# A change to a kernel

A Trainium2 kernel in raw Bass. Each change is traced through the code before it is run; then its result is given, and at the end why.

## The inputs

The reference program's inputs, by name, type and shape:

~~~text
x: float32 [4, 256, 128]
ctx_768: float32 [4, 512, 96]
g_xattn: float32 [2]
g_ffn: float32 [2]
L0_xattn_Wq: float32 [128, 128]
L0_xattn_bq: float32 [128]
L0_xattn_Wk: float32 [96, 128]
L0_xattn_bk: float32 [128]
L0_xattn_Wv: float32 [96, 128]
L0_xattn_bv: float32 [128]
L0_ffn_w_gate: float32 [352, 128]
L0_ffn_w_up: float32 [352, 128]
L0_ffn_w_down: float32 [128, 352]
L1_xattn_Wq: float32 [128, 128]
L1_xattn_bq: float32 [128]
L1_xattn_Wk: float32 [96, 128]
L1_xattn_bk: float32 [128]
L1_xattn_Wv: float32 [96, 128]
L1_xattn_bv: float32 [128]
L1_xattn_W1: float32 [128, 256]
L1_xattn_b1: float32 [256]
L1_xattn_W2: float32 [256, 128]
L1_xattn_b2: float32 [128]
L1_ffn_Wr: float32 [128, 8]
L1_ffn_W1: float32 [8, 128, 512]
L1_ffn_b1: float32 [8, 512]
L1_ffn_W2: float32 [8, 512, 128]
L1_ffn_b2: float32 [8, 128]
~~~

## The kernel

This version passes the check below. Parts that the changes do not touch are left out, as marked.

~~~python
from contextlib import ExitStack
import concourse.bass as bass
from concourse import mybir
ALU = mybir.AluOpType
ACT = mybir.ActivationFunctionType
AX_X = mybir.AxisListType.X
F32 = mybir.dt.float32
BF16 = mybir.dt.bfloat16
I32 = mybir.dt.int32
U32 = mybir.dt.uint32
P = 128
B, LQ, D = 4, 256, 128
LK, DT = 512, 96
NT = LQ // P
NC = LK // P
H, DH = 16, 8
HG, NG = 4, 4
FI = 352
QB = 16
E, F = 8, 512
T = B * LQ
TILES = T // P + E - 1
RING = 5
FC = F // P
REGION = T
EPS = 1e-5
Q_PARTS = [2, 1, 0, 1, 0, 0]
K_PARTS = [0, 1, 2, 0, 1, 0]
STACK = len(Q_PARTS) * DH
FILL = 112
# ... lines 31 to 38 stand in the diff
        (1.5, "w_norm"), (5.5, "s0"), (10.5, "w_magic"), (7.5, "v0"), (7.5, "pT0"), (11, "w_add"), (11, "pv0"),
        (14, "w_sub"), (13.5, "k1"), (13, "s1"), (14.5, "w_out"), (18, "k1_rest"), (17.5, "v1"), (15.5, "pT1"),
        (17.5, "k1_mid"), (17.5, "pv1"), (18, "w_turn"), (21.5, "k1_last"), (29.5, "k1_store")],
    "B": [
        (19.5, "b_stat"), (22, "b_ln"), (23, "xq_amax"), (23, "xq_inv"), (25, "xq_exp"), (25, "xq_magic"),
        (25, "xq_add"), (25, "xq_sub"), (28, "xqT"), (27.5, "b12"), (30, "gate0"), (32, "up0"), (35, "gate1"),
        (32.5, "hq_amax0"), (32.5, "hq_inv0"), (36, "up1"), (35.5, "hq_exp0"), (35.5, "hq_magic0"),
        (35.5, "hq_add0"), (35.5, "hq_sub0"), (38, "hq_amax1"), (38, "hq_inv1"), (41, "hq_exp1"), (41, "hq_magic1"),
        (41, "hq_add1"), (41.9, "hq_sub1"), (45, "hqT0"), (47, "down0"), (49, "hqT1"), (51, "down1"),
        (52.5, "c_stat"), (54, "c_ln"), (56, "cT"), (57, "q1"), (57, "q1_rest"), (59, "q1_mid"), (61, "q1_last"),
        (62.5, "q1_store")],
    "C": [
# ... lines 51 to 64 left out
        (132.5, "d_ln"), (135.5, "dT"), (137.5, "logit"), (137.5, "equal"), (137.5, "prefer"), (137.5, "first"),
        (137.5, "choose"), (138.5, "route"), (138.5, "gate"), (141, "rank"), (139.5, "dest")],
}
START = {"A": [0, 26, 58, 90], "B": [0, 32, 64, 96], "C": [0, 32, 64, 96]}
def in_order():
    steps = [(START[c][b] + s, i, b, n) for c in CHAINS for i, (s, n) in enumerate(CHAINS[c]) for b in range(B)]
    return [(b, n) for _, _, b, n in sorted(steps)]
ORDER = in_order()
def walk(shares):
    for b, name in ORDER:
        if name in shares:
            shares[name](b)
class Steps:
    def __init__(self, sem, names):
        self.sem, self.names, self.made = sem, names, 0
        self.at = {n: i + 1 for i, n in enumerate(names)}
        assert len(self.at) == len(names)
    def step(self, b, name):
        self.made += 1
        assert self.made == b * len(self.names) + self.at[name], (b, name, self.made)
        return self.sem, 1
    def after(self, b, name):
        return self.sem, b * len(self.names) + self.at[name]
# ... lines 88 to 93 left out
A_PE = ["ctxT", "k0", "aT", "q0"] + [f"{n}{t}" for t in range(NT) for n in ("s", "pT", "pv")]
A_ACT = ["ctxT", "k0", "a_ln0", "a_ln1", "aT", "q0"] + [f"{n}{t}" for t in range(NT) for n in ("p", "pT")]
# ... lines 96 to 101 left out
B_PE = ["xqT", "gate0", "up0", "gate1", "up1", "hqT0", "down0", "hqT1", "down1", "cT", "q1"]
B_ACT = ["xqT", "th0", "th1", "hqT0", "hqT1", "c_ln0", "c_ln1", "cT", "q1", "q1a"]
# ... lines 104 to 107 left out
SCORES = [f"s{g}_{i}" for g in range(NG) for i in range(8)]
GROUPS = [f"g{g}" for g in range(NG)]
SPLITS = [f"n{g}_{x}" for g in range(NG) for x in "arbc"]
UNITS = [f"e{g}_{i}" for g in range(NG) for i in range(8)]
T_PE = ["oT0", "oT1", "outT", "w1", "w2", "dT", "logit", "rank"]
T_DVE = (["orc0", "o0", "orc1", "o1", "x3"] + ln_names("d")
         + ["lmx", "leq", "lrank", "lfirst", "onehot", "lsub", "lsum", "pmax", "gate", "pos", "pick", "dest", "desti",
            "count"])
T_ACT = ["outT", "h0", "h1", "d_ln0", "d_ln1", "dT", "lexp"]
T_POOL = root_names("d") + ["tokens"]
def flamingo_kernel(nc, a):
    out = a["out"]
    with ExitStack() as ctx:
        def sb(name, shape, dt=F32):
            return ctx.enter_context(nc.sbuf_tensor(name, shape, dt))
        def pb(name, shape, dt=F32):
            return ctx.enter_context(nc.psum_tensor(name, shape, dt))
        def sem(name):
# ... lines 126 to 133 stand in the diff
        onesb = sb("onesb", [P, P], BF16)
        below = sb("below", [P, P], BF16)
        ones_rows = sb("ones_rows", [3, LK], BF16)
# ... lines 137 to 143 stand in the diff
        gains = sb("gains", [P, 4])
        wq0 = sb("wq0", [P, P])
        wk0 = sb("wk0", [DT + 1, P])
        wv0 = sb("wv0", [DT + 1, P])
# ... lines 148 to 161 left out
        w1s = sb("w1s", [P, RING * F])
# ... lines 163 to 168 left out
        x_in = sb("x_in", [P, B * LQ])
        ctxT = sb("ctxT", [DT + 1, LK])
# ... lines 171 to 175 left out
        v_all = sb("v_all", [P, B * NC * D])
# ... lines 177 to 195 left out
        x1_all = sb("x1_all", [P, B * LQ])
# ... lines 197 to 205 left out
        xqT = sb("xqT", [P, LQ])
# ... lines 207 to 215 left out
        qs = sb("qs", [ROWS, NG * HG * LQ], BF16)
        ks = sb("ks", [ROWS, NG * HG * LK], BF16)
        b_rows = ks[0:3, 0:E * (F + D)]
        nmx = sb("nmx", [P, NG * NT * HG])
        nmr = sb("nmr", [P, 2 * NG * NT * HG])
        nmp = sb("nmp", [P, NG * NT * 3 * HG], BF16)
        nmT = sb("nmT", [3 * HG, NG * LQ], BF16)
# ... lines 223 to 236 left out
        ou = sb("ou", [P, NG * LQ])
# ... lines 238 to 242 left out
        pay = sb("pay", [P, NT * PAY])
# ... lines 244 to 255 left out
        dest = sb("dest", [P, NT])
        desti = sb("desti", [P, NT], I32)
# ... lines 258 to 264 left out
        t_exp = sb("t_exp", [P, TILES])
        t_off = sb("t_off", [P, TILES])
        t_used = sb("t_used", [P, TILES])
        t_row = sb("t_row", [P, TILES])
# ... lines 269 to 275 stand in the diff
        ehT = pT[:, o + RING * P:o + RING * (P + F)]
# ... lines 277 to 285 stand in the diff
        psB = pb("psB", [P, 2 * 512])
        psC = pb("psC", [P, 512])
        psD = pb("psD", [P, 512])
        psG = pb("psG", [P, 512])
        psX = pb("psX", [P, 512])
        ape, aact = Steps(sem("a_pe"), A_PE), Steps(sem("a_act"), A_ACT)
# ... lines 292 to 306 left out
        tdve, tpool = Steps(sem("tail_dve"), T_DVE), Steps(sem("tail_pool"), T_POOL)
# ... lines 308 to 311 left out
        g_loaded, b_rows_loaded = sem("g_loaded"), sem("b_rows_loaded")
        ones_done, consts = sem("ones_done"), sem("consts")
        kp_stored, qp_stored = sem("kp_stored"), sem("qp_stored")
        qk_loaded = [sem(f"qk_loaded{g}") for g in range(NG)]
# ... lines 316 to 330 stand in the diff
        w1_slot_loaded = [sem(f"w1_slot_loaded{u}") for u in range(RING)]
        bias_dve2, b1_ready = sem("tile_bias_dve"), sem("tile_bias_ready")
        def r3(ap, n):
            return ap.rearrange("p (n i) -> p n i", n=n)
        def wide(ap, n):
            m = ap.shape[1]
            return ap.rearrange("p (m o) -> p m o", o=1).broadcast_to([ap.shape[0], m, n])
        def stacked(x, g, w, first=0, last=ROWS):
            return x[first:last, g * HG * w:(g + 1) * HG * w]
        block = ctx.enter_context(nc.Block())
        def load_ctx(sp, b):
            sp.dma_start(r3(ctx_in[:, :], NC), a["ctx_768"][b].rearrange("(c p) d -> p c d", p=P)
                         ).then_inc(ctx_loaded, 16)
        def store_parts(sp, b, dram, parts, w, stored):
            n, o = len(Q_PARTS), 0
            for k in range(3):
                sp.dma_start(dram[(b * n + o) * P:(b * n + o + 3 - k) * P, :].rearrange("(s p) m -> p s m", p=P),
                             parts[k]).then_inc(stored, 16)
                o += 3 - k
        def load_parts(sp, b, dst, dram, g, w):
# ... lines 351 to 371 stand in the diff
                if len(src.shape) == 1:
                    src = src.rearrange("(a d) -> a d", a=1) if dst.shape[0] == 1 else src.rearrange("(d a) -> d a", a=1)
                sp.dma_start(dst, src).then_inc(loaded, 16)
            load_ctx(sp, 0)
            load(wk0[0:DT, :], a["L0_xattn_Wk"], wk_loaded)
            load(wk0[DT:DT + 1, :], a["L0_xattn_bk"], wk_loaded)
            load(bq[:, 0:1], a["L0_xattn_bq"], wq_loaded)
            load(wv0[0:DT, :], a["L0_xattn_Wv"], wv_loaded)
            load(wv0[DT:DT + 1, :], a["L0_xattn_bv"], wv_loaded)
            sp.wait_ge(pad_ready, 1)
            for w, col in ((a["L0_ffn_w_gate"], 0), (a["L0_ffn_w_up"], FI)):
                r = 0
                while r < FI:
                    n = min(FI - r, P - (col + r) % P)
                    q, j = (col + r) % P, (col + r) // P
                    load(qw_in[q:q + n, j * D:(j + 1) * D], w[r:r + n, :], qw_loaded)
                    r += n
            load(qw_in[:, 6 * D:NQW], a["L0_ffn_w_down"], qw_loaded)
            load(gains[:, 0:2], a["g_xattn"].partition_broadcast(P), g_loaded)
            load(gains[:, 2:4], a["g_ffn"].partition_broadcast(P), g_loaded)
            load(wk1_in[0:DT, :], a["L1_xattn_Wk"], w1_loaded)
            load(wk1_in[DT:DT + 1, :], a["L1_xattn_bk"], w1_loaded)
            load(wq1_in, a["L1_xattn_Wq"], w1_loaded)
            load(bq1_in, a["L1_xattn_bq"], w1_loaded)
            load(wv1[0:DT, :], a["L1_xattn_Wv"], wv_loaded)
            load(wv1[DT:DT + 1, :], a["L1_xattn_bv"], wv_loaded)
            sp.wait_ge(*ape.after(0, "ctxT"))
            load_ctx(sp, 1)
            load(b12[:, 0:F], a["L1_ffn_b1"], b12_loaded)
            load(b12[:, F:F + D], a["L1_ffn_b2"], b12_loaded)
            load(r3(x_in[:, LQ:B * LQ], (B - 1) * NT), a["x"][1:B].rearrange("b (t p) d -> p (b t) d", p=P),
                 x_rest_loaded)
            load(ff_w1[:, :], a["L1_xattn_W1"], w_loaded)
            load(ff_b1[:, 0:1], a["L1_xattn_b1"][0:P], w_loaded)
            load(ff_b1[:, 1:2], a["L1_xattn_b1"][P:2 * P], w_loaded)
            load(ff_w2[:, :, :], a["L1_xattn_W2"].rearrange("(c p) d -> p c d", p=P), w_loaded)
            load(ff_b2[:, :], a["L1_xattn_b2"].partition_broadcast(P), w_loaded)
            load(wr[:, :], a["L1_ffn_Wr"], w_loaded)
            sp.wait_ge(ones_done, 1)
            sp.wait_ge(stacks_cleared, 2)
            sp.dma_start(r3(ks[FILL:ROWS, :], H),
                         ones_rows[:, :].rearrange("s (o m) -> s o m", o=1).broadcast_to([3, H, LK])
                         ).then_inc(ks_ones, 16)
            sp.dma_start(w2e[:, :].rearrange("p (e c d) -> p (e c) d", e=E, d=D),
                         a["L1_ffn_W2"].rearrange("e (c p) d -> p (e c) d", p=P)).then_inc(ew_loaded, 16)
            def ctxT(b):
                if 0 < b < B - 1:
                    sp.wait_ge(*ape.after(b, "ctxT"))
                    load_ctx(sp, b + 1)
            def k1_store(b):
                sp.wait_ge(*k1_parts.after(b, "k1c"))
                p = r3(k1p[:, :], 3)
                store_parts(sp, b, k_parts, (p, p[:, 0:2, :], p[:, 0:1, :]), LK, kp_stored)
            def q1_store(b):
                sp.wait_ge(*q1_parts.after(b, "q1c"))
                p = r3(q1p[:, :], 3)
                store_parts(sp, b, q_parts, (p, p[:, 1:3, :], p[:, 2:3, :]), LQ, qp_stored)
            def load_group(g):
                def f(b):
                    if g == 0:
                        sp.wait_ge(kp_stored, 48 * (b + 1))
                    if b:
                        sp.wait_ge(*scoresT.after(b - 1, f"e{g}_7"))
                    load_parts(sp, b, ks, k_parts, g, LK)
                    if g == 0:
                        sp.wait_ge(qp_stored, 48 * (b + 1))
                    load_parts(sp, b, qs, q_parts, g, LQ)
                return f
            def n_move(g):
                def f(b):
                    sp.wait_ge(*copied.after(b, f"g{g}"))
                    sp.dma_start(stacked(qs, g, LQ, FILL, ROWS),
                                 nmT[:, g * LQ:(g + 1) * LQ]).then_inc(nm_loaded[g], 16)
                return f
            def experts_in(b):
                if b == 0:
# ... lines 448 to 463 stand in the diff
            return nc.tensor.matmul(o, l, r, start=start, stop=stop, **k)
        def mm4(o, l, r, start=True, stop=True):
            for j in range(4):
                last = nc.tensor.matmul(o[32 * j:32 * j + 32, :], l[:, 32 * j:32 * j + 32], r, start=start, stop=stop,
# ... lines 468 to 473 left out
        def pe_steps(pe):
            s = {}
            def step(name):
                return lambda f: s.__setitem__(name, f)
            @step("ctxT")
            def _(b):
# ... lines 480 to 485 left out
                last.then_inc(*ape.step(b, "ctxT"))
            @step("k0")
            def _(b):
# ... lines 489 to 491 left out
                pe.wait_ge(*aact.after(b, "ctxT"))
                mm4(psD[:, :], wk0[:, :], ctxT[:, :]).then_inc(*ape.step(b, "k0"))
            @step("k1")
            def _(b):
# ... lines 496 to 498 left out
                mm4(psX[:, :], wk1[:, :], ctxT[:, :]).then_inc(*kv_pe.step(b, "k1"))
            for name, w in (("v0", wv0), ("v1", wv1)):
                @step(name)
                def _(b, name=name, w=w):
# ... lines 503 to 508 left out
                    for c in range(NC):
                        last = mm4(psX[:, c * D:(c + 1) * D], ctxT[:, c * P:(c + 1) * P], w[:, :])
                    last.then_inc(*kv_pe.step(b, name))
            @step("aT")
            def _(b):
                pe.wait_ge(*aact.after(b, "k0"))
                pe.wait_ge(*aact.after(b, "a_ln1"))
                transposes(psD, ln_a, NT).then_inc(*ape.step(b, "aT"))
            @step("q0")
            def _(b):
                if b == 0:
                    pe.wait_ge(wq_loaded, 32)
                pe.wait_ge(*aact.after(b, "aT"))
                mm4(psD[:, 0:LQ], wq0[:, :], lnT[:, :]).then_inc(*ape.step(b, "q0"))
            for t in range(NT):
                @step(f"s{t}")
                def _(b, t=t):
                    pe.wait_ge(*(aact.after(b, "q0") if t == 0 else adve.after(b, "x10")))
# ... lines 527 to 551 left out
            @step("xqT")
            def _(b):
# ... lines 554 to 556 left out
                transposes(psG, xq, NT).then_inc(*bpe.step(b, "xqT"))
            for t in range(NT):
                @step(f"gate{t}")
                def _(b, t=t):
                    if b == 0 and t == 0:
                        pe.wait_ge(set_act, 3)
                    pe.wait_ge(*(bact.after(b, "xqT") if t == 0 else bdve.after(b, "h0")))
                    mm4(psG[:, 0:FI], xqT[:, t * P:(t + 1) * P], guT[:, 0:FI]).then_inc(*bpe.step(b, f"gate{t}"))
                @step(f"up{t}")
                def _(b, t=t):
                    pe.wait_ge(*bdve.after(b, f"u{t}"))
                    mm4(psG[:, 0:FI], xqT[:, t * P:(t + 1) * P], guT[:, FI:2 * FI]).then_inc(*bpe.step(b, f"up{t}"))
# ... lines 569 to 584 left out
            @step("cT")
            def _(b):
                pe.wait_ge(*bact.after(b, "c_ln1"))
                transposes(psG, ln_c, NT).then_inc(*bpe.step(b, "cT"))
            @step("q1")
            def _(b):
                pe.wait_ge(*bact.after(b, "cT"))
                mm4(psG[:, 0:LQ], wq1[:, :], ln_cT[:, :]).then_inc(*bpe.step(b, "q1"))
            for g in range(NG):
# ... lines 594 to 643 left out
                def _(b, g=g):
# ... lines 645 to 647 left out
                    if g < NG - 1:
                        pe.wait_ge(*copied.after(b, f"g{g + 1}"))
                    elif b < B - 1:
# ... lines 651 to 660 left out
            for t in range(NT):
                @step(f"oT{t}")
                def _(b, t=t):
                    if t:
                        pe.wait_ge(*tdve.after(b, "o0"))
                    else:
                        pe.wait_ge(*ou_ready.after(b, "g3"))
                        if b:
                            pe.wait_ge(*tdve.after(b - 1, "count"))
                        else:
                            pe.wait_ge(*kv_act.after(B - 1, "v1"))
                    for g in range(NG):
                        last = nc.tensor.transpose(psX[:, g * P:(g + 1) * P],
                                                   ou[:, g * LQ + t * P:g * LQ + (t + 1) * P], ident[:, :])
                    last.then_inc(*tpe.step(b, f"oT{t}"))
            @step("outT")
            def _(b):
                pe.wait_ge(*tdve.after(b, "o1"))
# ... lines 679 to 696 left out
            def _(b):
                pe.wait_ge(*tact.after(b, "d_ln1"))
                for t in range(NT):
                    last = nc.tensor.transpose(psX[:, t * P:(t + 1) * P], pay[:, t * PAY:t * PAY + D], ident[:, :])
# ... lines 701 to 708 left out
            def _(b):
                pe.wait_ge(*tdve.after(b, "lsub"))
# ... lines 711 to 718 left out
        def slot(x, u, w):
            u = u % RING
# ... lines 721 to 725 left out
        def turn_bank(k):
            return (psD[:, 0:P], psX[:, 0:P])[k % 2]
        def down_bank(k):
            return (psC[:, 0:D], psG[:, 0:D])[k % 2]
# ... lines 730 to 736 stand in the diff
        def pe_up(pe, k):
            pe.wait_ge(e_xT, k + 1)
            pe.wait_ge(w1_slot_loaded[k % RING], 16 * (k // RING) + 16)
            if k >= 2:
# ... lines 741 to 745 left out
        def pe_down(pe, k, e):
            if k >= 2:
                pe.wait_ge(e_out, k - 1)
            mm(down_bank(k), onesb[0:3, :], b_rows[:, bass.ds(e * (F + D) + F, D)], True, False)
            for c in range(FC):
                pe.wait_ge(e_act, FC * k + c + 1)
                last = mm(down_bank(k), slot(ehT, k, F)[:, c * P:(c + 1) * P], w2e[:, bass.ds(e * F + c * D, D)], False,
# ... lines 753 to 755 left out
        def _(pe):
# ... lines 757 to 759 left out
            def v1(b):
                if b == 0:
                    pe.wait_ge(consts, CONSTS)
# ... lines 763 to 773 left out
            pe.wait_ge(plan_dve, PLAN)
# ... lines 775 to 792 left out
        def act_steps(act):
            s = {}
            def step(name):
                return lambda f: s.__setitem__(name, f)
# ... lines 797 to 810 left out
            def _(b):
                act_ln(act, b, "d", 3, lambda t: pay[:, t * PAY + D:t * PAY + 2 * D],
                       lambda t: pay[:, t * PAY:t * PAY + D], tact, tpool)
            for name, dst in (("ctxT", ctxT[0:DT, :]), ("k0", k0T[:, :])):
                @step(name)
                def _(b, name=name, dst=dst):
                    act.wait_ge(*ape.after(b, name))
                    if name == "ctxT" and b:
# ... lines 819 to 847 left out
            @step("aT")
            def _(b):
                act.wait_ge(*ape.after(b, "aT"))
                nc.scalar.copy(lnT[:, :], psD[:, 0:LQ]).then_inc(*aact.step(b, "aT"))
            @step("q0")
            def _(b):
                act.wait_ge(*ape.after(b, "q0"))
                if b == 0:
                    act.wait_ge(bqs_ready, 1)
                nc.scalar.activation(q0T[:, :], psD[:, 0:LQ], ACT.Identity, bias=bqs[:, 0:1],
                                     scale=float(D) ** -0.5).then_inc(*aact.step(b, "q0"))
            for t in range(NT):
# ... lines 860 to 869 left out
                @step(f"gate{t}")
                def _(b, t=t):
                    act.wait_ge(*bpe.after(b, f"gate{t}"))
# ... lines 873 to 890 left out
            @step("xqT")
            def _(b):
                act.wait_ge(*bpe.after(b, "xqT"))
                nc.scalar.copy(xqT[:, :], psG[:, 0:LQ]).then_inc(*bact.step(b, "xqT"))
            @step("cT")
            def _(b):
                act.wait_ge(*bpe.after(b, "cT"))
                nc.scalar.copy(ln_cT[:, :], psG[:, 0:LQ]).then_inc(*bact.step(b, "cT"))
# ... lines 899 to 909 left out
            for g in range(NG):
# ... lines 911 to 922 left out
                                             ACT.Exp).then_inc(*probs.step(b, f"e{g}_{i}"))
                @step(f"values{g}")
                def _(b, g=g):
                    act.wait_ge(*values.after(b, f"g{g}"))
# ... lines 927 to 933 stand in the diff
                act.wait_ge(*tpe.after(b, "outT"))
                nc.scalar.copy(oT[:, :], psX[:, 0:LQ]).then_inc(*tact.step(b, "outT"))
            @step("w1")
            def _(b):
# ... lines 938 to 946 left out
            def _(b):
                act.wait_ge(*tdve.after(b, "lsub"))
                nc.scalar.activation(lexp[:, :], lsub[:, :], ACT.Exp).then_inc(*tact.step(b, "lexp"))
            return s
        def w1_load(act, k):
            e = act.value_load(exp_i[0:1, bass.ds(k, 1)], min_val=0, max_val=E - 1)
            act.dma_start(slot(w1s, k, F), a["L1_ffn_W1"][bass.ds(e, 1)].rearrange("o d f -> (o d) f")
                          ).then_inc(w1_slot_loaded[k % RING], 16)
        def act_tile(act, k):
# ... lines 956 to 960 left out
            if k + RING < TILES:
                w1_load(act, k + RING)
        @block.scalar
        def _(act):
            def load(dst, src, loaded):
                act.dma_start(dst, src).then_inc(loaded, 16)
            load(r3(x_in[:, 0:LQ], NT), a["x"][0].rearrange("(t p) d -> p t d", p=P), x_loaded)
            load(wq0[:, :], a["L0_xattn_Wq"], wq_loaded)
            s = act_steps(act)
            v0_step = s["v0"]
            def v0_and_constants(b):
# ... lines 972 to 974 left out
                v0_step(b)
                if b == 0:
                    act.wait_ge(w1_loaded, 64)
                    for dst, src in ((wk1[:, :], wk1_in), (wq1[:, :], wq1_in), (bq1_row, bq1_in)):
# ... lines 979 to 984 stand in the diff
                w1_load(act, k)
            nc.scalar.activation(th[:, 0:1], gains[:, 0:1], ACT.Gelu)
            act.wait_ge(b1_ready, 1)
            for k in range(TILES):
# ... lines 989 to 997 left out
        def quant_shares(dve, s, names, steps, pool, p, src, n, o, before=None):
# ... lines 999 to 1014 left out
            def exponent(b):
                dve.wait_ge(*pool.after(b, f"{p}_norm"))
                nc.vector.tensor_scalar(exp.bitcast(I32), norm.bitcast(I32), 0x7F800000, None,
# ... lines 1018 to 1029 left out
        def dve_steps(dve):
            s = {}
            def step(name):
                return lambda f: s.__setitem__(name, f)
# ... lines 1034 to 1042 left out
            for t in range(NT):
# ... lines 1044 to 1061 left out
                @step(f"gate{t}")
# ... lines 1063 to 1078 left out
                def _(b, t=t):
                    dve.wait_ge(*tpe.after(b, f"oT{t}"))
                    o = psX[:, :].rearrange("p (h e) -> p h e", e=32)
                    nc.vector.reciprocal(orc[:, t * H:(t + 1) * H].rearrange("p (h o) -> p h o", o=1),
                                         o[:, :, DH:DH + 1]).then_inc(*tdve.step(b, f"orc{t}"))
                    dve.wait_ge(*tdve.after(b, f"orc{t}"))
                    nc.vector.tensor_tensor(r3(o1[:, t * D:(t + 1) * D], H), o[:, :, 0:DH],
                                            wide(orc[:, t * H:(t + 1) * H], DH), ALU.mult).then_inc(*tdve.step(b, f"o{t}"))
# ... lines 1087 to 1119 left out
            def _(b):
# ... lines 1121 to 1123 left out
                w_step(nc.vector.tensor_tensor(w_norm.rearrange("p (n i) -> p n i", i=QB), w3, wide(w_inv, QB), ALU.mult))
            @step("w_magic")
            def _(b):
                if b:
                    return
                w_step(nc.vector.tensor_scalar(w_exp.bitcast(I32), w_norm.bitcast(I32), 0x7F800000, None,
# ... lines 1130 to 1142 left out
            def _(b):
                if b:
                    return
                w_step(nc.vector.tensor_tensor(w_add.rearrange("p (n i) -> p n i", i=QB),
                                               w_add.rearrange("p (n i) -> p n i", i=QB), wide(w_scale, QB), ALU.mult))
# ... lines 1148 to 1161 left out
            for g in range(NG):
# ... lines 1163 to 1178 left out
            pv = r3(pay[:, :], NT)
            lg = r3(psX[:, 0:NT * E], NT)
            def done(i, b, x):
                i.then_inc(*tdve.step(b, x))
                dve.wait_ge(*tdve.after(b, x))
            @step("w2")
            def _(b):
# ... lines 1186 to 1192 stand in the diff
            def _(b):
                dve_stat(dve, b, tdve, "d", lambda t: pay[:, t * PAY + D:t * PAY + 2 * D], 3)
            @step("logit")
            def _(b):
                dve.wait_ge(*tpe.after(b, "logit"))
                nc.vector.tensor_reduce(lmx[:, :], lg, AX_X, ALU.max).then_inc(*tdve.step(b, "lmx"))
            @step("equal")
            def _(b):
                dve.wait_ge(*tdve.after(b, "lmx"))
                nc.vector.tensor_tensor(r3(leq[:, :], NT), lg, wide(lmx[:, :], E),
                                        ALU.is_ge).then_inc(*tdve.step(b, "leq"))
            @step("prefer")
            def _(b):
                if b == 0:
                    dve.wait_ge(consts, CONSTS)
                dve.wait_ge(*tdve.after(b, "leq"))
                nc.vector.tensor_tensor(lrank[:, :], leq[:, :], first_w[:, :],
                                        ALU.mult).then_inc(*tdve.step(b, "lrank"))
            @step("first")
            def _(b):
                dve.wait_ge(*tdve.after(b, "lrank"))
                nc.vector.tensor_reduce(lfirst[:, :], r3(lrank[:, :], NT), AX_X,
                                        ALU.max).then_inc(*tdve.step(b, "lfirst"))
            @step("choose")
            def _(b):
                dve.wait_ge(*tdve.after(b, "lfirst"))
                nc.vector.tensor_tensor(r3(onehot[:, :], NT), r3(lrank[:, :], NT), wide(lfirst[:, :], E),
                                        ALU.is_equal).then_inc(*tdve.step(b, "onehot"))
                nc.vector.tensor_tensor(r3(lsub[:, :], NT), lg, wide(lmx[:, :], E),
                                        ALU.subtract).then_inc(*tdve.step(b, "lsub"))
            @step("route")
            def _(b):
                dve.wait_ge(*tact.after(b, "lexp"))
                nc.vector.tensor_reduce(lsum[:, :], r3(lexp[:, :], NT), AX_X, ALU.add).then_inc(*tdve.step(b, "lsum"))
            @step("gate")
            def _(b):
                dve.wait_ge(*tdve.after(b, "lsum"))
                done(nc.vector.reciprocal(pmax[:, :], lsum[:, :]), b, "pmax")
                nc.vector.tensor_scalar(pv[:, :, 2 * D:2 * D + 1], pmax[:, :].rearrange("p (t o) -> p t o", o=1),
                                        tg[:, 3:4], None, ALU.mult).then_inc(*tdve.step(b, "gate"))
            @step("rank")
            def _(b):
                dve.wait_ge(*tpe.after(b, "rank"))
                done(nc.vector.tensor_tensor(pos[:, :], psX[:, 0:NT * E], count[:, :], ALU.add), b, "pos")
# ... lines 1237 to 1243 stand in the diff
            return s
        def dve_turned(dve, k):
            dve.wait_ge(e_turned, k + 1)
            nc.vector.tensor_copy(slot(xgT, k, P), turn_bank(k)).then_inc(e_xT, 1)
        def dve_tile(dve, k):
            u = k % RING
# ... lines 1250 to 1252 left out
            if k >= RING:
                dve.wait_ge(out_scattered[u], 16 * (k // RING))
            nc.vector.scalar_tensor_tensor(eo[:, u * D:(u + 1) * D], down_bank(k),
                                           xg[:, u * PAY + 2 * D:u * PAY + 2 * D + 1],
                                           xg[:, u * PAY + D:u * PAY + 2 * D], ALU.mult, ALU.add).then_inc(e_out, 1)
        @block.vector
        def _(dve):
            dve.memset(pay[:, :], 0.0)
            dve.memset(ones_rows[:, :], 1.0).then_inc(ones_done, 1)
            nc.vector.memset(ctxT[DT:DT + 1, :], 1.0).then_inc(v_pad, 1)
# ... lines 1263 to 1273 left out
            def b12(b):
                b12_step(b)
                if b == 0:
# ... lines 1277 to 1280 left out
                    dve.wait_ge(consts, CONSTS)
# ... lines 1282 to 1286 left out
            def plan(i, wait=True):
                pn[0] += 1
                i.then_inc(plan_dve, 1)
                if wait:
                    dve.wait_ge(plan_dve, pn[0])
            dve.wait_ge(*tdve.after(B - 1, "count"))
# ... lines 1293 to 1296 left out
            ends = tile_end[:, :].rearrange("p (o e) -> p o e", o=1).broadcast_to([P, TILES, E])
            sizes = n_tiles[:, :].rearrange("p (o e) -> p o e", o=1).broadcast_to([P, TILES, E])
            plan(nc.vector.tensor_tensor(r3(passed[:, :], TILES), ends, r3(tile_no[:, :], TILES), ALU.is_le))
            plan(nc.vector.tensor_tensor(r3(skipped[:, :], TILES), r3(passed[:, :], TILES), sizes, ALU.mult))
            plan(nc.vector.tensor_reduce(t_off[:, :], r3(skipped[:, :], TILES)[:, :, 0:E - 1], AX_X, ALU.add), False)
            plan(nc.vector.tensor_reduce(t_exp[:, :], r3(passed[:, :], TILES)[:, :, 0:E - 1], AX_X, ALU.add), False)
            plan(nc.vector.tensor_scalar(t_used[:, :].rearrange("p (k o) -> p k o", o=1),
                                         r3(passed[:, :], TILES)[:, :, E - 1:E], -1.0, 1.0, ALU.mult, ALU.add))
            plan(nc.vector.tensor_tensor(t_row[:, :], r3(tile_no[:, :], TILES)[:, :, 0:1].rearrange("p k o -> p (k o)"),
                                         t_off[:, :], ALU.subtract), False)
            plan(nc.vector.tensor_copy(exp_i[:, 0:TILES], t_exp[:, :]))
            plan(nc.vector.scalar_tensor_tensor(t_row2[:, :], t_exp[:, :], float(REGION // P), t_row[:, :], ALU.mult,
                                                ALU.add))
            plan(nc.vector.scalar_tensor_tensor(t_row3[:, :], t_row2[:, :], -float(E * REGION // P), t_used[:, :],
                                                ALU.add, ALU.mult))
            plan(nc.vector.tensor_scalar(exp_i[:, TILES:2 * TILES], t_row3[:, :], float(P), float(E * REGION), ALU.mult,
                                         ALU.add))
            tiles = t_exp[:, :].rearrange("p (k o) -> p k o", o=1).broadcast_to([P, TILES, E])
            nc.vector.tensor_tensor(r3(t_is[:, :], TILES), tiles, r3(exp_no[:, :], TILES), ALU.is_equal
                                    ).then_inc(bias_dve2, 1)
            dve.wait_ge(bias_dve2, 2)
            nc.vector.tensor_tensor(b1_pick.rearrange("p (k c e) -> p k c e", k=TILES, c=FC),
                                    t_is[:, :].rearrange("p (k o e) -> p k o e", k=TILES, o=1
                                                         ).broadcast_to([P, TILES, FC, E]),
                                    b1T[:, :].rearrange("p (o c e) -> p o c e", o=1, c=FC
                                                        ).broadcast_to([P, TILES, FC, E]), ALU.mult
# ... lines 1323 to 1330 left out
        def pool_rstd(pool, b, p, n, steps, dsteps):
            if b == 0 and p == "a":
                pool.wait_ge(consts, CONSTS)
# ... lines 1334 to 1356 left out
        def pool_norm(pool, b, steps, dsteps, p, src, n, o=0):
            pool.wait_ge(*dsteps.after(b, f"{p}_inv"))
            nc.gpsimd.tensor_tensor(q_norm[:, o:o + n].rearrange("p (n i) -> p n i", i=QB),
                                    src.rearrange("p (n i) -> p n i", i=QB), wide(q_inv[:, o // QB:(o + n) // QB], QB),
                                    ALU.mult).then_inc(*steps.step(b, f"{p}_norm"))
        def pool_out(pool, b, steps, dsteps, p, dst, n, o=0):
            pool.wait_ge(*dsteps.after(b, f"{p}_sub"))
            nc.gpsimd.tensor_tensor(dst.rearrange("p (n i) -> p n i", i=QB),
                                    q_add[:, o:o + n].rearrange("p (n i) -> p n i", i=QB),
                                    wide(q_scale[:, o // QB:(o + n) // QB], QB),
                                    ALU.mult).then_inc(*steps.step(b, f"{p}_out"))
        def pool_steps(pool):
            s = {}
            def step(name):
                return lambda f: s.__setitem__(name, f)
# ... lines 1372 to 1401 left out
            def _(b):
                if b:
                    pool.wait_ge(*bpe.after(b - 1, "xqT"))
# ... lines 1405 to 1415 left out
            for g in range(NG):
                @step(f"n_split{g}")
                def _(b, g=g):
                    m = r3(nmx[:, g * NT * HG:(g + 1) * NT * HG], NT)
                    r = r3(nmr[:, g * NT * HG:(g + 1) * NT * HG], NT)
# ... lines 1421 to 1436 left out
            def _(b):
                pool.wait_ge(*bdve.after(b, "x21"))
                if b:
                    pool.wait_ge(*tdve.after(b - 1, "x3"))
                else:
                    pool.wait_ge(set_dve, 2)
                nc.gpsimd.tensor_tensor(r3(x2b[:, :], NT), r3(x2[:, b * LQ:(b + 1) * LQ], NT),
                                        ff_b2g[:, :].rearrange("p (o d) -> p o d", o=1).broadcast_to([P, NT, D]),
                                        ALU.add).then_inc(*x2b_ready.step(b, "x2b"))
            @step("d_stat")
            def _(b):
                pool_rstd(pool, b, "d", 3, tpool, tdve)
# ... lines 1449 to 1464 stand in the diff
            def const(i):
                i.then_inc(consts, 1)
                pool.wait_ge(consts, len(made) + 1)
                made.append(1)
            made = []
            nc.gpsimd.memset(qw_in[:, 5 * D:6 * D], 0.0).then_inc(pad_ready, 1)
            const(nc.gpsimd.memset(ident[:, :], 0.0))
            const(nc.gpsimd.affine_select(out=ident[:, :], in_=ident[:, :], compare_op=ALU.not_equal, fill=1.0, base=0,
                                          pattern=[[-1, P]], channel_multiplier=1))
            const(nc.gpsimd.tensor_copy(identb[:, :], ident[:, :]))
            const(nc.gpsimd.memset(ones[:, :], 1.0))
            const(nc.gpsimd.memset(onesb[:, :], 1.0))
            const(nc.gpsimd.affine_select(out=below[:, :], in_=onesb[:, :], compare_op=ALU.is_gt, fill=0.0, base=0,
                                          pattern=[[1, P]], channel_multiplier=-1))
            const(nc.gpsimd.memset(neg_half[:, :], -0.5))
            const(nc.gpsimd.memset(eps_t[:, :], EPS))
            const(nc.gpsimd.memset(neg_one[:, :], -1.0))
            const(nc.gpsimd.iota(first_w[:, :], [[0, NT], [-1, E]], base=E, channel_multiplier=0,
                                 allow_small_or_imprecise_dtypes=True))
            const(nc.gpsimd.iota(region_base[:, :], [[0, NT], [REGION, E]], base=0, channel_multiplier=0,
                                 allow_small_or_imprecise_dtypes=True))
            const(nc.gpsimd.iota(token_id[:, :], [[P, B * NT]], base=0, channel_multiplier=1))
            const(nc.gpsimd.iota(tile_no[:, :], [[1, TILES], [0, E]], base=0, channel_multiplier=0,
# ... lines 1488 to 1529 stand in the diff
        'L1_ffn_Wr', 'L1_ffn_W1', 'L1_ffn_b1', 'L1_ffn_W2', 'L1_ffn_b2']
def kernel(**inputs):
    import numpy as np
    import concourse.bacc as bacc
    from concourse.bass_utils import run_bass_kernel_spmd
    nc = bacc.Bacc("TRN2", target_bir_lowering=False, num_devices=1)
    arrays, aps = {}, {}
    for name in _INS:
        v = np.ascontiguousarray(inputs[name])
        arrays[f"in_{name}"] = v
        aps[name] = nc.dram_tensor(f"in_{name}", v.shape, mybir.dt.from_np(v.dtype), kind="ExternalInput").ap()
    aps["out"] = nc.dram_tensor("out_rows", (T, D), F32, kind="ExternalOutput").ap()
    flamingo_kernel(nc, aps)
    r = run_bass_kernel_spmd(nc, [arrays], core_ids=[0])
    return r.results[0]["out_rows"].reshape(B, LQ, D)
~~~

## The check

Each version is built for the chip and then run in the instruction-level simulator with its race detector on. The run must end, and the outputs must be finite and agree with the reference within bounds. A version can fail by a data race, a semaphore race, a deadlock, NaN or inf, wrong values, a read of memory that it has not written, or a refusal by the build. The simulator fills memory that was never written with NaN and refuses most reads of bytes that still belong to an earlier tile.

## Change 1, to the kernel above

~~~diff
--- before.py
+++ after.py
@@ -31,8 +31,9 @@
 ROWS = FILL + 3
 FIRST = FILL - STACK
 PAY = 2 * D + 4
-IDW = 16
-CLEAR = 5
+BLANKS = 13
+BLANK_AT = [(0, "s0"), (0, "pT0"), (0, "s1"), (0, "pT1"), (0, "xqT"), (0, "gate0"), (0, "gate1"), (0, "hqT0"),
+            (0, "hqT1"), (0, "cT"), (1, "aT"), (1, "q0"), (1, "s0")]
 CHAINS = {
     "A": [
         (-5.5, "ctxT"), (-3.5, "k0"), (-2.5, "a_stat"), (-1, "a_ln"), (1, "aT"), (0.5, "w_scale"), (3.5, "q0"),
@@ -126,8 +127,7 @@
             return ctx.enter_context(nc.semaphore(name))
         q_parts = nc.dram_tensor("q_parts", (B * len(Q_PARTS) * P, LQ), BF16, kind="Internal").ap()
         k_parts = nc.dram_tensor("k_parts", (B * len(K_PARTS) * P, LK), BF16, kind="Internal").ap()
-        row_dram = nc.dram_tensor("row_dram", (T + P, PAY), F32, kind="Internal").ap()
-        slot_token = nc.dram_tensor("slot_token", (E * REGION + P, IDW), I32, kind="Internal").ap()
+        row_dram = nc.dram_tensor("row_dram", (E * REGION + P, PAY), F32, kind="Internal").ap()
         ident = sb("ident", [P, P])
         identb = sb("identb", [P, P], BF16)
         ones = sb("ones", [P, P])
@@ -137,7 +137,6 @@
         neg_half = sb("neg_half", [P, NT])
         eps_t = sb("eps_t", [P, NT])
         neg_one = sb("neg_one", [P, NT])
-        token_now = sb("token_now", [P, NT * IDW], I32)
         first_w = sb("first_w", [P, NT * E])
         region_base = sb("region_base", [P, NT * E])
         token_id = sb("token_id", [P, B * NT], I32)
@@ -269,7 +268,6 @@
         t_row2 = sb("t_row2", [P, TILES])
         t_row3 = sb("t_row3", [P, TILES])
         exp_i = sb("exp_i", [P, 2 * TILES], I32)
-        ids = sb("ids", [P, TILES], I32)
         xg = pT[:, 0:RING * PAY]
         o = RING * (PAY + D)
         xgT = pT[:, o:o + RING * P]
@@ -277,9 +275,8 @@
         b1_pick = pT[:, o + RING * (P + F):o + RING * (P + F) + TILES * FC * E]
         eo = pT[:, RING * PAY:RING * (PAY + D)]
         tg = sb("tg", [P, 4])
-        NONE = (E * REGION + P) * IDW // (CLEAR * P)
-        no_token = ou[:, 0:NONE].bitcast(I32)
-        zero_rows = ou[:, NG * LQ - PAY:NG * LQ]
+        blank = ou[:, 0:PAY]
+        TOKEN = 2 * D + 1
         PLAN = 14
         CONSTS = 16
         psA = pb("psA", [P, 2 * 512])
@@ -316,15 +313,13 @@
         ks_ones, pad_ready, v_pad = sem("ks_ones"), sem("pad_ready"), sem("v_pad")
         stacks_cleared = sem("stacks_cleared")
         nm_loaded = [sem(f"nm_loaded{g}") for g in range(NG)]
-        table_cleared, ids_scattered, rows_stored = sem("table_cleared"), sem("ids_scattered"), sem("rows_stored")
+        blank_ready, rows_blank, rows_scattered = sem("blank_ready"), sem("rows_blank"), sem("rows_scattered")
         set_dve, set_act, set_pe = sem("set_dve"), sem("set_act"), sem("set_pe")
         w_dve, bias_dve, tg_ready, perm_ready, bq1_ready, bqs_ready = (sem("w_dve"), sem("bias_dve"), sem("tg_ready"),
                                                                        sem("perm_ready"), sem("bq1_ready"),
                                                                        sem("bqs_ready"))
         plan_dve = sem("plan_dve")
-        first_ids_loaded = [sem(f"ids_loaded{k}") for k in range(RING)]
-        ids_loaded = [sem("middle_ids_loaded"), sem("last_ids_loaded")]
-        rows_gathered = [sem(f"rows_gathered{u}") for u in range(RING)]
+        rows_loaded = [sem(f"rows_loaded{u}") for u in range(RING)]
         out_scattered = [sem(f"out_scattered{u}") for u in range(RING)]
         e_turned, e_up, e_down = sem("e_turned"), sem("e_up"), sem("e_down")
         e_xT, e_act, e_out = sem("e_xT"), sem("e_act"), sem("e_out")
@@ -351,21 +346,21 @@
             n = len(Q_PARTS)
             src = dram[b * n * P:(b + 1) * n * P, :].rearrange("(r h) m -> r h m", h=H)[:, g * HG:(g + 1) * HG, :]
             sp.dma_start(r3(stacked(dst, g, w, FIRST, FILL), HG), src).then_inc(qk_loaded[g], 16)
-        def load_ids(eng):
+        def load_rows(sp):
             def row_of(k):
-                return eng.value_load(exp_i[0:1, bass.ds(k + TILES, 1)], min_val=0, max_val=E * REGION)
-            def load(k, row, loaded):
-                eng.dma_start(ids[:, bass.ds(k, 1)], slot_token[bass.ds(row, P), 0:1],
-                              allow_slow_non_contiguous=True).then_inc(loaded, 16)
-            eng.wait_ge(plan_dve, PLAN)
+                return sp.value_load(exp_i[0:1, bass.ds(k + TILES, 1)], min_val=0, max_val=E * REGION)
+            def load(k, row):
+                sp.dma_start(xg[:, (k % RING) * PAY:(k % RING + 1) * PAY], row_dram[bass.ds(row, P), :]
+                             ).then_inc(rows_loaded[k % RING], 16)
+            sp.wait_ge(plan_dve, PLAN)
             rows = {k: row_of(k) for k in range(RING)}
-            eng.wait_ge(ids_scattered, 16 * B * NT)
-            for k in rows:
-                load(k, rows[k], first_ids_loaded[k])
-            middle = RING + (TILES - RING) // 2
-            for part, (first, last) in enumerate(((RING, middle), (middle, TILES))):
-                with eng.Fori(first, last) as k:
-                    load(k, row_of(k), ids_loaded[part])
+            sp.wait_ge(rows_scattered, 16 * B * NT)
+            for k in range(RING):
+                load(k, rows[k])
+            for k in range(RING, TILES):
+                row = row_of(k)
+                sp.wait_ge(out_scattered[k % RING], 16 * (k // RING))
+                load(k, row)
         @block.sync
         def _(sp):
             def load(dst, src, loaded):
@@ -448,16 +443,12 @@
                     sp.wait_ge(bias_dve, 4)
                     for s, part in enumerate((b12a, b12b, b12c)):
                         sp.dma_start(b_rows[s:s + 1, :], part).then_inc(b_rows_loaded, 16)
-            def dest(b):
-                sp.wait_ge(*tdve.after(b, "gate"))
-                sp.dma_start(row_dram[b * LQ:(b + 1) * LQ, :].rearrange("(t p) c -> p t c", t=NT),
-                             r3(pay[:, :], NT)).then_inc(rows_stored, 16)
-            shares = {"ctxT": ctxT, "k1_store": k1_store, "q1_store": q1_store, "up0": experts_in, "dest": dest}
+            shares = {"ctxT": ctxT, "k1_store": k1_store, "q1_store": q1_store, "up0": experts_in}
             for g in range(NG):
                 shares[f"load{g}"] = load_group(g)
                 shares[f"n_move{g}"] = n_move(g)
             walk(shares)
-            load_ids(sp)
+            load_rows(sp)
             for u in range(RING):
                 sp.wait_ge(out_scattered[u], 16 * (TILES // RING))
         def mm(o, l, r, start=True, stop=True, **k):
@@ -730,7 +721,7 @@
         def tile_expert(pe, k):
             return pe.value_load(exp_i[0:1, bass.ds(k, 1)], min_val=0, max_val=E - 1)
         def pe_turn(pe, k):
-            pe.wait_ge(rows_gathered[k % RING], 16 * (k // RING) + 16)
+            pe.wait_ge(rows_loaded[k % RING], 16 * (k // RING) + 16)
             if k >= 2:
                 pe.wait_ge(e_xT, k - 1)
             nc.tensor.transpose(turn_bank(k), slot(xg, k, PAY)[:, 0:D], ident[:, :]).then_inc(e_turned, 1)
@@ -927,7 +918,7 @@
                     if g == 0 and b:
                         act.wait_ge(*tpe.after(b - 1, "oT1"))
                     if g == 0 and b == 0:
-                        act.wait_ge(table_cleared, 16 * (CLEAR + 1))
+                        act.wait_ge(rows_blank, 16 * BLANKS)
                     nc.scalar.copy(ou[:, g * LQ:(g + 1) * LQ], psC[:, 0:LQ]).then_inc(*ou_ready.step(b, f"g{g}"))
             @step("outT")
             def _(b):
@@ -979,6 +970,20 @@
                         nc.scalar.copy(dst.rearrange("p (d h) -> p d h", h=H),
                                        src.rearrange("p (h d) -> p d h", h=H)).then_inc(perm_ready, 1)
             s["v0"] = v0_and_constants
+            def blank_first(n, b_at, name):
+                then = s[name]
+                def f(b):
+                    if b == b_at:
+                        if n == 0:
+                            act.wait_ge(blank_ready, 1)
+                        rows = row_dram[n * BLOCK:(n + 1) * BLOCK, :].rearrange("(n p) c -> p n c", p=P)
+                        act.dma_start(rows, blank.rearrange("p (o c) -> p o c", o=1).broadcast_to([P, BLOCK // P, PAY])
+                                      ).then_inc(rows_blank, 16)
+                    then(b)
+                s[name] = f
+            BLOCK = (E * REGION + P) // BLANKS
+            for n, (b_at, name) in enumerate(BLANK_AT):
+                blank_first(n, b_at, name)
             walk(s)
             act.wait_ge(plan_dve, PLAN)
             for k in range(RING):
@@ -1186,7 +1191,7 @@
                 dve.wait_ge(*tpe.after(b, "w2"))
                 dve.wait_ge(*x2b_ready.after(b, "x2b"))
                 if b:
-                    dve.wait_ge(rows_stored, 16 * b)
+                    dve.wait_ge(rows_scattered, 16 * NT * b)
                 done(nc.vector.scalar_tensor_tensor(pv[:, :, D:2 * D], r3(psX[:, 0:LQ], NT), tg[:, 1:2],
                                                     r3(x2b[:, :], NT), ALU.mult, ALU.add), b, "x3")
             @step("d_stat")
@@ -1237,7 +1242,7 @@
                 done(nc.vector.tensor_tensor(pick[:, :], pos[:, :], onehot[:, :], ALU.mult), b, "pick")
                 done(nc.vector.tensor_reduce(dest[:, :], r3(pick[:, :], NT), AX_X, ALU.add), b, "dest")
                 if b:
-                    dve.wait_ge(ids_scattered, 16 * NT * b)
+                    dve.wait_ge(rows_scattered, 16 * NT * b)
                 nc.vector.tensor_copy(desti[:, :], dest[:, :]).then_inc(*tdve.step(b, "desti"))
                 nc.vector.tensor_tensor(count[:, :], psX[:, 2 * E:4 * E], count[:, :],
                                         ALU.add).then_inc(*tdve.step(b, "count"))
@@ -1449,16 +1454,17 @@
             @step("logit")
             def _(b):
                 if b:
-                    pool.wait_ge(ids_scattered, 16 * NT * b)
-                nc.gpsimd.tensor_copy(r3(token_now[:, :], NT), wide(token_id[:, b * NT:(b + 1) * NT], IDW)).then_inc(*tpool.step(b, "tokens"))
+                    pool.wait_ge(rows_scattered, 16 * NT * b)
+                nc.gpsimd.tensor_copy(r3(pay[:, :].bitcast(I32), NT)[:, :, TOKEN:TOKEN + 1],
+                                      token_id[:, b * NT:(b + 1) * NT].rearrange("p (t o) -> p t o", o=1)).then_inc(*tpool.step(b, "tokens"))
             @step("dest")
             def _(b):
                 pool.wait_ge(*tpool.after(b, "tokens"))
                 pool.wait_ge(*tdve.after(b, "desti"))
                 for t in range(NT):
-                    nc.gpsimd.indirect_dma_start(slot_token[:, :],
+                    nc.gpsimd.indirect_dma_start(row_dram[:, :],
                                                  bass.IndirectOffsetOnAxis(desti[:, t:t + 1].bitcast(U32), 0),
-                                                 token_now[:, t * IDW:(t + 1) * IDW], None).then_inc(ids_scattered, 16)
+                                                 pay[:, t * PAY:(t + 1) * PAY], None).then_inc(rows_scattered, 16)
             return s
         @block.gpsimd
         def _(pool):
@@ -1488,42 +1494,23 @@
                                  allow_small_or_imprecise_dtypes=True))
             const(nc.gpsimd.iota(exp_no[:, :], [[0, TILES], [1, E]], base=0, channel_multiplier=0,
                                  allow_small_or_imprecise_dtypes=True))
-            const(nc.gpsimd.memset(zero_rows, 0.0))
-            const(nc.gpsimd.iota(no_token, [[0, NONE]], base=T, channel_multiplier=0))
-            cleared = slot_token.rearrange("(k p n) o -> k p (n o)", k=CLEAR, p=P)
-            for k in range(CLEAR):
-                pool.dma_start(cleared[k], no_token).then_inc(table_cleared, 16)
-            pool.dma_start(row_dram[T:T + P, :], zero_rows).then_inc(table_cleared, 16)
+            const(nc.gpsimd.memset(blank, 0.0))
+            nc.gpsimd.iota(blank[:, TOKEN:TOKEN + 1].bitcast(I32), [[0, 1]], base=T, channel_multiplier=0
+                           ).then_inc(blank_ready, 1)
             s = pool_steps(pool)
             first_dest = s["dest"]
             def dest(b):
                 if b == 0:
-                    pool.wait_ge(table_cleared, 16 * (CLEAR + 1))
+                    pool.wait_ge(rows_blank, 16 * BLANKS)
                 first_dest(b)
             s["dest"] = dest
             walk(s)
-            pool.wait_ge(rows_stored, 16 * B)
-            def gather(k):
-                u = k % RING
-                nc.gpsimd.indirect_dma_start(xg[:, u * PAY:(u + 1) * PAY], None, row_dram[:, :],
-                                             bass.IndirectOffsetOnAxis(ids[:, k:k + 1].bitcast(U32), 0)
-                                             ).then_inc(rows_gathered[u], 16)
-            for k in range(RING):
-                pool.wait_ge(first_ids_loaded[k], 16)
-                gather(k)
             for k in range(TILES):
                 u = k % RING
                 pool.wait_ge(e_out, k + 1)
-                nc.gpsimd.indirect_dma_start(out, bass.IndirectOffsetOnAxis(ids[:, k:k + 1].bitcast(U32), 0),
-                                             eo[:, u * D:(u + 1) * D], None, bounds_check=T - 1,
-                                             oob_is_err=False).then_inc(out_scattered[u], 16)
-                middle = RING + (TILES - RING) // 2
-                if k == 0:
-                    pool.wait_ge(ids_loaded[0], 16 * (middle - RING))
-                if k + RING == middle:
-                    pool.wait_ge(ids_loaded[1], 16 * (TILES - middle))
-                if k + RING < TILES:
-                    gather(k + RING)
+                token = xg[:, u * PAY + TOKEN:u * PAY + TOKEN + 1].bitcast(U32)
+                nc.gpsimd.indirect_dma_start(out, bass.IndirectOffsetOnAxis(token, 0), eo[:, u * D:(u + 1) * D], None,
+                                             bounds_check=T - 1, oob_is_err=False).then_inc(out_scattered[u], 16)
 _INS = ['x', 'ctx_768', 'g_xattn', 'g_ffn', 'L0_xattn_Wq', 'L0_xattn_bq', 'L0_xattn_Wk', 'L0_xattn_bk', 'L0_xattn_Wv',
         'L0_xattn_bv', 'L0_ffn_w_gate', 'L0_ffn_w_up', 'L0_ffn_w_down', 'L1_xattn_Wq', 'L1_xattn_bq', 'L1_xattn_Wk',
         'L1_xattn_bk', 'L1_xattn_Wv', 'L1_xattn_bv', 'L1_xattn_W1', 'L1_xattn_b1', 'L1_xattn_W2', 'L1_xattn_b2',
~~~

### Trace

1. Inventory of the diff, in order.
 - Constants: `IDW` and `CLEAR` go. `BLANKS = 13` and the 13-entry list `BLANK_AT` come.
 - DRAM: `slot_token` goes. `row_dram` grows from (T + P, PAY) to (E*REGION + P, PAY).
 - SBUF: `token_now` and `ids` go.
 - `no_token` and `zero_rows` (both in `ou`) become `blank = ou[:, 0:PAY]`, with `TOKEN = 2 * D + 1`. `PLAN = 14` and `CONSTS = 16` stand as context.
 - Semaphores: `table_cleared`, `ids_scattered`, `rows_stored`, the ids semaphores and `rows_gathered` go. `blank_ready`, `rows_blank`, `rows_scattered` and `rows_loaded[u]` come.
 - SP: `load_ids` becomes `load_rows`, and the `dest` share with its store of `pay` goes.
 - PE: `pe_turn` waits on `rows_loaded`.
 - ACT: the first `ou` write waits on `rows_blank`, and 13 blanking DMAs are hooked in front of steps.
 - DVE: x3 and desti wait on `rows_scattered`.
 - Pool: the token goes into `pay`, and the scatter writes `row_dram`.
 - Pool start: the two last `const` calls become one `const` plus an iota that increments `blank_ready`. Gathers go.

2. Blank geometry. E*REGION + P = 8*1024 + 128 = 8320, and 8320/13 = 640 = `BLOCK`, so BLOCK/P = 5. Block n covers rows 640n to 640n+639, and n = 12 ends at 8319. The destination is "(n p) c -> p n c", 128 x 5 x 260. The source is `blank` with a zero-step middle dim. The Trainium skill allows a source that repeats. Each destination element is named once. Both sides are fp32, so ACT's queue does no cast. The list holds 10 entries at b = 0 and 3 at b = 1: 13 DMAs, which matches `16 * BLANKS` = 208.

3. Is the last blank issued before ACT's own wait for 208? It hangs on (1, "s0"), at START 26 + 5.5 = 31.5. The latest b = 0 hook is cT at 56. `values0` for b = 0 needs scores, which need q1_store at 62.5, so it comes later on ACT. This wait makes no cycle by itself. "s0" is wrapped twice, and each wrapper captured its own `then`, so both fire. ACT's registrations for s0, s1, hqT0 and hqT1 are in left-out lines.

4. `blank` bytes. Pool memsets `ou[:, 0:260]` through `const`, which waits for its completion. The iota then writes column 257 and increments `blank_ready`. ACT waits for that at n = 0. The read of `blank` follows both writes.

5. Loads in `load_rows`. k = 0..4 use slots 0..4 with no slot wait. k = 5 waits `out_scattered[0]` for 16, met by scatter 0, which needs `e_out` 1. k = 9 waits slot 4 for 16. k = 14 waits slot 4 for 32, met by the scatter of k = 9. PE waits 16*(k//5) + 16: 16, 32, 48. The sequence is consistent, with at most one load per slot in flight.

6. Does the load overwrite a slot still being read? Scatter k reads eo and the token column of xg, and it is issued after `e_out` reaches k + 1. That follows DVE's read of the gate and x3 columns and the PE transpose that fed the tile. SP waits for the scatter's full count, which closes slot reuse.

7. `pay` reuse between batches. The scatters of batch b read all 260 columns. DVE writes x3 only after `rows_scattered` reaches 16*NT*b = 32b, and Pool writes the token after the same count. Later writers of `pay` (d_ln, gate) come after x3 through `tdve`, `tpool` and `tact`. The scatter itself is issued after desti and after tokens on Pool, and desti follows gate on DVE. These orders hold as far as the lines are printed.

8. Values. A row that no token takes keeps T = 1024 in column 257, above `bounds_check=T - 1`, so it is dropped. An unused tile reads from row 8192 onward, which block 12 blanks (7680 to 8319). Pool waits 208 before its first scatter, so a blank cannot overwrite a token's row.

9. The constants semaphore. `const` does `i.then_inc(consts, 1)` and then `pool.wait_ge(consts, len(made) + 1)`. Calls in the printed code: ident memset 1, ident affine_select 2, identb 3, ones 4, onesb 5, below 6, neg_half 7, eps_t 8, neg_one 9, first_w 10, region_base 11, token_id 12, tile_no 13, exp_no 14. Before the change zero_rows made 15 and no_token made 16, exactly `CONSTS = 16`.

10. After the change the fifteenth is `const(nc.gpsimd.memset(blank, 0.0))`. The following iota stands outside `const`: it has `.then_inc(blank_ready, 1)` and does not touch `consts`. So `consts` ends at 15. Is `CONSTS` lowered? The hunk that rewrites `blank` carries `CONSTS = 16` as an unchanged context line.

11. Could another engine give the sixteenth increment? The old total was already 16 from Pool alone. `const` waits for its own running count, so an outside increment would let those waits pass early. No hunk adds one either, since the only new `then_inc` targets are `rows_loaded`, `rows_blank`, `blank_ready` and `rows_scattered`. The count stays at 15.

12. Who waits for 16? Pool: `if b == 0 and p == "a": pool.wait_ge(consts, CONSTS)` in `pool_rstd`, early in the walk. PE: in `v1`, `if b == 0: pe.wait_ge(consts, CONSTS)`. DVE: in `b12` and in "prefer". Pool has finished its constants and blocks on a value that nothing will produce. Its root for chain a never comes, so the layer norm, aT and everything behind stop. PE blocks in its own walk as well. No schedule avoids this, since the wait exceeds the total of all increments.

13. Other places. For legality, the token copy on Pool is int32 to int32 in SBUF, and the scatters run on GpSimd, the engine for indirect DMA. Space shrinks with `token_now` and `ids` gone. The new offset operand is a `[P, 1]` column bitcast to U32, the same form as the removed `ids` column. No printed operand gives the build a reason to refuse.

14. Weighing. The ring, blanking, `pay` ordering and row values close on the printed lines. The missing increment is certain: `consts` stops at 15 while Pool, PE and DVE wait for 16, and Pool meets it in its first batch, before any output is written. The forecast is a hang, whether found at build or when the simulator stops.

Verdict before the run: it deadlocks (chance of passing: 2 in 100).

### Result

The version deadlocked.

~~~text
DeadlockException: Deadlock detected!
simulate(): machine quiescent with 16 timeline(s) still parked — deadlock:
  Core 0: PL is stuck at I-5372 (EventSemaphore, just before kernel.py:1342): consts (Sem148) is 15 and must be >= 16. Everything found on this core that adds to it has run; PL I-5368 (Memset, kernel.py:1497) is the last in program order.
  Core 0: DVE is stuck at I-4316 (TensorReduce, kernel.py:1052): a_pe (Sem100)
~~~

## Trying a fix

Steps 9 to 12 found this. The message's `consts (Sem148) is 15 and must be >= 16` is the Pool wait on `CONSTS`, and the `Memset` at kernel.py:1497 is the fifteenth and last increment. The count must match the fifteen `const` calls. DVE's `a_pe` line, cut after the name, is likely a consequence.

~~~diff
--- before.py
+++ after.py
@@ -279,5 +279,5 @@
         TOKEN = 2 * D + 1
         PLAN = 14
-        CONSTS = 16
+        CONSTS = 15
         psA = pb("psA", [P, 2 * 512])
         psB = pb("psB", [P, 2 * 512])
~~~

Every wait written with `CONSTS` now asks for 15, which the last `const` call supplies after all earlier constants. The iota on `blank` needs no place in that count, because ACT's first blanking DMA waits for `blank_ready`. The risk is a second fault behind the hang, in the blanking, the scatter of `pay` or the slot loads. Their printed waits close, but several hooked steps and tile lines are left out, so a pass is likely, not sure. Chance of passing: 87 in 100.

The patched version passed the check.

The run confirms that fifteen increments satisfy the waits on `CONSTS` and that the simulator finds no second fault behind the hang; the patched version was not run on a chip. The patch cures the fault. It adds no order and gives up no part of the change. The iota on `blank` keeps its guard in `act.wait_ge(blank_ready, 1)`, and the printed code shows no other place to mend.

## Why change 1 failed

The deciding rule comes from the code and the message: a wait above the sum of all increments never ends. Before the change the `zero_rows` and `no_token` calls brought the helper's total up to the threshold, so the same waits passed. A chip would hang too (not run), since the debugging page of the Trainium skill names an unsatisfiable semaphore wait as a usual cause.

The trace in hindsight. The trace's forecast was right, by the right cause. Steps 9 to 12 decided it, and their count holds.

Step 14 is false in "while Pool, PE and DVE wait for 16": the message shows DVE parked on `a_pe`, not on `consts`. PE's parking place is not shown. In the printed order `aT` comes before `v1`, so PE likely stops there, not at `v1`.

Steps 3 and 7 rested partly on left-out lines (ACT's `s0` and other registrations, the `d_ln` writers). The patched version keeps the blanking, ring, `pay` and scatter lines, so the simulator found no fault in them; that settles nothing about the chip.

To carry over. When a change adds, removes or moves an increment of a counting semaphore, such as a call of `const`, recount the increments and compare the total with every threshold that is waited for, even where the threshold appears only as unchanged context.
